# A change to a kernel

A Trainium2 kernel in Tile for eight cores. Each change is traced through the code before it is run; then its result is given, and at the end why.

## The inputs

From the reference program:

~~~python
kernel_name = 'mk_flamingo_gated_d1_seqx_r4_2f8323'
~~~

The reference program's inputs, by name, type and shape, before any split over the cores:

~~~text
x: bfloat16 [16, 128, 1024]
ctx_4096: bfloat16 [16, 128, 1024]
g_xattn: bfloat16 [1]
g_ffn: bfloat16 [1]
L0_xattn_Wq: bfloat16 [1024, 1024]
L0_xattn_bq: bfloat16 [1024]
L0_xattn_Wk: bfloat16 [1024, 1024]
L0_xattn_bk: bfloat16 [1024]
L0_ffn_A_w: bfloat16 [512, 1024]
L0_ffn_B_w: bfloat16 [1024, 512]
L0_ffn_Wq_w: bfloat16 [16, 1024]
L0_ffn_keys: bfloat16 [64, 16]
~~~

## The kernel

This version passes the check below.

~~~python
import concourse.bass as bass
from concourse import mybir
from concourse.libnrt import (
    PhysicalAddress,
    get_dma_mask_from_physical,
    logical_to_physical_core_id,
)
from concourse.masks import make_identity
BF = mybir.dt.bfloat16
F32 = mybir.dt.float32
AF = mybir.ActivationFunctionType
OP = mybir.AluOpType
AX = mybir.AxisListType
EPS = 1e-5
NEG = -3.0e38
ALL8 = ("core_a", "core_b", "hbm")
def input_shard_spec():
    return {
        "x": (ALL8, None, None),
        "ctx_4096": (ALL8, None, None),
        "L0_xattn_Wq": (None, ("core_a", "core_b")),
        "L0_xattn_Wk": (None, "hbm"),
        "L0_ffn_A_w": (ALL8, None),
        "L0_ffn_B_w": (ALL8, None),
    }
def _to_rank0(arm):
    rank = arm.logical % 8
    me = int(arm) % 128
    dst = logical_to_physical_core_id(arm.logical - rank, arm.node_id_4, trn_type="TRN2")
    pa = PhysicalAddress.from_phys(dst)
    return rank, pa, get_dma_mask_from_physical(me, dst)
def kernel(tc, ins, outs):
    nc = tc.nc
    x, ctx = ins["x"], ins["ctx_4096"]
    Wq, Wk = ins["L0_xattn_Wq"], ins["L0_xattn_Wk"]
    bq = ins["L0_xattn_bq"]
    A, B = ins["L0_ffn_A_w"], ins["L0_ffn_B_w"]
    Wr, keys = ins["L0_ffn_Wq_w"], ins["L0_ffn_keys"]
    gx, gf = ins["g_xattn"], ins["g_ffn"]
    out = outs[0]
    GROUPS = [list(range(8))]
    RUNS = [((1, 6), (6, 8)), ((1, 6), (6, 8)), ((1, 3), (3, 6), (6, 8)), ((4, 6), (1, 4), (6, 8))]
    with (
        tc.sbuf_pool(name="main", bufs=1) as sb,
        tc.sbuf_pool(name="work", bufs=2) as wk,
        tc.psum_pool(name="ps", bufs=4) as ps,
        tc.psum_pool(name="acc", bufs=1) as pacc,
    ):
        mall = [sb.tile([128, 8, 514], BF, name=f"mall{c}") for c in range(2)]
        wall_a = sb.tile([128, 8, 512], BF, name="wall_a")
        wall_b = sb.tile([128, 8, 512], BF, name="wall_b")
        gat = [
            [sb.tile([128, hi - lo, 512], BF, name=f"gat{p}_{lo}") for lo, hi in RUNS[p]] for p in range(4)
        ]
        wq_sb = sb.tile([128, 8, 256], BF, name="wq_sb")
        wk_sb = [sb.tile([128, 8, 256], BF, name=f"wk_sb{c}") for c in range(2)]
        bq_sb = sb.tile([128, 8], BF, name="bq_sb")
        xs = [sb.tile([128, 1024], BF, name=f"xs{b}") for b in range(2)]
        cs = [sb.tile([128, 1024], BF, name=f"cs{b}") for b in range(2)]
        a_sb = sb.tile([64, 1024], BF, name="a_sb")
        b_sb = sb.tile([128, 512], BF, name="b_sb")
        wr_sb = sb.tile([16, 1024], BF, name="wr_sb")
        key_sb = sb.tile([64, 16], BF, name="key_sb")
        g_sb = sb.tile([128, 2], BF, name="g_sb")
        wq_v = Wq.rearrange("(p k) c -> p k c", k=8)
        wk_v = Wk.rearrange("(p k) c -> p k c", k=8)
        for i in range(2):
            ks = slice(4 * i, 4 * i + 4)
            nc.sync.dma_start(wk_sb[0][:, ks, :], wk_v[:, ks, 0:256])
            nc.scalar.dma_start(wq_sb[:, ks, :], wq_v[:, ks, :])
        nc.scalar.dma_start(bq_sb[:], bq.rearrange("(p k) -> p k", k=8))
        nc.sync.dma_start(xs[0][:], x[0])
        nc.scalar.dma_start(xs[1][:], x[1])
        nc.sync.dma_start(wk_sb[1][:], wk_v[:, :, 256:512])
        nc.scalar.dma_start(wr_sb[:], Wr[:, :])
        nc.scalar.dma_start(key_sb[:], keys[:, :])
        nc.scalar.preload_act_table_set("natural_log_exp_and_others")
        warm = sb.tile([128, 512], BF, name="warm")
        nc.vector.memset(warm[:], 0.0)
        eps_t = sb.tile([128, 1], F32, name="eps_t")
        nc.vector.memset(eps_t[:], EPS)
        ident = sb.tile([128, 128], BF, name="ident")
        make_identity(nc, ident[:])
        x2p = [[pacc.tile([128, 512], F32, name=f"x2_{b}{h}") for h in range(2)] for b in range(2)]
        with tc.collective(
            replica_groups=GROUPS,
            shared_outs=[t[:] for t in (*mall, wall_a, wall_b, *(t for g in gat for t in g))],
            sems=14,
        ) as cc:
            s_m, s_wa, s_wb = cc.sems[0:2], cc.sems[2], cc.sems[3]
            s_g = [cc.sems[4:6], cc.sems[6:8], cc.sems[8:11], cc.sems[11:14]]
            def keep_warm(n, pw=None):
                pw = pw or ps.tile([128, 512], F32, name="pw", tag="ps")
                for _ in range(n):
                    nc.tensor.matmul(pw[:], warm[:, 0:128], warm[:], start=True, stop=True)
            def m_piece(c):
                mine = sb.tile([128, 514], BF, name=f"mine{c}")
                pm = x2p[c]
                pu = ps.tile([128, 2], F32, name=f"pu{c}", tag="ps")
                for k in range(8):
                    for i in range(2):
                        nc.tensor.matmul(
                            pm[i][:, 0:256], wq_sb[:, k, i * 128 : (i + 1) * 128], wk_sb[c][:, k, :],
                            start=(k == 0), stop=(k == 7),
                        )
                for y in range(2):
                    for k in range(8):
                        nc.tensor.matmul(
                            pu[:, y : y + 1], wk_sb[c][:, k, y * 128 : (y + 1) * 128], bq_sb[:, k : k + 1],
                            start=(k == 0), stop=(k == 7),
                        )
                if c:
                    nc.vector.tensor_copy(mine[:, 0:256], pm[0][:, 0:256])
                else:
                    nc.scalar.copy(mine[:, 0:256], pm[0][:, 0:256])
                nc.scalar.copy(mine[:, 256:512], pm[1][:, 0:256])
                nc.scalar.mul(mine[:, 512:514], pu[:], 1.0 / 32)
                inc = cc.remote_dma_broadcast_einops(mall[c][:], mine[:], remote_sem=s_m[c], repeat="R p f -> S p R f")
                cc.wait_inc(s_m[c], inc, acquire=[mall[c][:]])
            xnT = sb.tile([128, 8, 2, 128], BF, name="xnT")
            rstd1 = [sb.tile([128, 1], F32, name=f"rstd1_{b}") for b in range(2)]
            h1 = [sb.tile([128, 1], F32, name=f"hl_{b}") for b in range(2)]
            st1 = [sb.tile([128, 2, 6], F32, name=f"st{b}") for b in range(2)]
            mv1 = [sb.tile([128, 2], F32, name=f"mv{b}") for b in range(2)]
            xn = [sb.tile([128, 1024], BF, name=f"xn{b}") for b in range(2)]
            def ln1_stats(b, h):
                nc.vector.bn_stats(st1[b][:, h, :], xs[b][:, h * 512 : (h + 1) * 512])
            def ln1_rstd(b):
                nc.vector.bn_aggr(mv1[b][:], st1[b][:].rearrange("p a b -> p (a b)"))
                ln = wk.tile([128, 1], F32, name="ln")
                nc.scalar.activation(ln[:], mv1[b][:, 1:2], AF.Ln, bias=eps_t[:])
                nc.scalar.activation(rstd1[b][:], ln[:], AF.Exp, scale=-0.5)
                nc.scalar.mul(h1[b][:], ln[:], 0.5)
            def ln1_xn(b):
                nc.vector.tensor_scalar(xn[b][:], xs[b][:], mv1[b][:, 0:1], rstd1[b][:], OP.subtract, OP.mult)
            def xn_trans(b):
                px = [ps.tile([128, 4, 128], BF, name=f"px{j}", tag="ps") for j in range(2)]
                for k in range(8):
                    nc.tensor.transpose(px[k // 4][:, k % 4, :], xn[b][:, k * 128 : (k + 1) * 128], ident[:])
                nc.vector.tensor_copy(xnT[:, 0:4, b, :], px[0][:])
                nc.scalar.copy(xnT[:, 4:8, b, :], px[1][:])
            wm_a = sb.tile([128, 512], BF, name="wm_a")
            wm_b = sb.tile([128, 512], BF, name="wm_b")
            asum = sb.tile([64, 1], F32, name="asum")
            ac = sb.tile([64, 1024], BF, name="ac")
            def a_center():
                nc.vector.reduce_sum(asum[:], a_sb[:], axis=AX.X)
                nc.vector.tensor_scalar(asum[:], asum[:], 1.0 / 1024, None, OP.mult)
                nc.vector.tensor_scalar(ac[:], a_sb[:], asum[:], None, OP.subtract)
            def a_share():
                pa = ps.tile([128, 8, 64], BF, name="pa", tag="ps")
                for k in range(8):
                    nc.tensor.transpose(pa[:, k, :], ac[:, k * 128 : (k + 1) * 128], ident[:64, :64])
                nc.vector.tensor_copy(wm_a[:], pa[:].rearrange("p k n -> p (k n)"))
                inc = cc.remote_dma_broadcast_einops(wall_a[:], wm_a[:], remote_sem=s_wa, repeat="R p f -> S p R f")
                cc.wait_inc(s_wa, inc, acquire=[wall_a[:]])
            def b_share():
                pb = ps.tile([128, 4, 128], BF, name="pb", tag="ps")
                for k in range(4):
                    nc.tensor.transpose(pb[:, k, :], b_sb[:, k * 128 : (k + 1) * 128], ident[:])
                nc.scalar.copy(wm_b[:], pb[:].rearrange("p k n -> p (k n)"))
            def b_send():
                inc = cc.remote_dma_broadcast_einops(wall_b[:], wm_b[:], remote_sem=s_wb, repeat="R p f -> S p R f")
                cc.wait_inc(s_wb, inc, acquire=[wall_b[:]])
            gT = sb.tile([128, 8, 256], BF, name="gT")
            uf = [sb.tile([128, 2, 2], F32, name=f"uf{c}") for c in range(2)]
            flip = [0]
            def g_tile(h, yy, b, act=None):
                c, y2 = divmod(yy, 2)
                pg = ps.tile([128, 128], F32, name="pg", tag="ps")
                for k in range(8):
                    ab, i = divmod(k, 2)
                    c0 = i * 256 + y2 * 128
                    nc.tensor.matmul(
                        pg[:], mall[c][:, ab * 2 + h, c0 : c0 + 128], xnT[:, k, b, :],
                        start=(k == 0), stop=(k == 7),
                    )
                dst = gT[:, h * 4 + yy, b * 128 : (b + 1) * 128]
                flip[0] ^= 1
                if act is not None:
                    flip[0] = act
                if flip[0]:
                    nc.scalar.activation(dst, pg[:], AF.Identity, bias=uf[c][:, h, y2 : y2 + 1], scale=1.0 / 32)
                else:
                    nc.vector.tensor_scalar(dst, pg[:], 1.0 / 32, uf[c][:, h, y2 : y2 + 1], OP.mult, OP.add)
            T = [dict(), dict()]
            cT = sb.tile([128, 8, 2, 128], BF, name="cT")
            def c_trans(b):
                T[b]["pc"] = pc = [ps.tile([128, 4, 128], BF, name=f"pc{j}", tag="ps") for j in range(2)]
                for k in range(8):
                    nc.tensor.transpose(pc[k // 4][:, k % 4, :], cs[b][:, k * 128 : (k + 1) * 128], ident[:])
            def c_evac(b):
                nc.vector.tensor_copy(cT[:, 0:4, b, :], T[b]["pc"][0][:])
                nc.scalar.copy(cT[:, 4:8, b, :], T[b]["pc"][1][:])
            tg = sb.tile([128, 2], F32, name="tg")
            tgr = [sb.tile([128, 1], F32, name=f"tgr{b}") for b in range(2)]
            def gates_exp():
                nc.vector.tensor_scalar(tg[:], g_sb[:], 40.0, None, OP.min)
                nc.scalar.activation(tg[:], tg[:], AF.Exp, scale=2.0)
            def gates():
                nc.vector.tensor_scalar(tg[:], tg[:], 1.0, None, OP.add)
                nc.vector.reciprocal(tg[:], tg[:])
                nc.vector.tensor_scalar(tg[:], tg[:], -2.0, 1.0, OP.mult, OP.add)
                for b in range(2):
                    nc.vector.tensor_scalar(tgr[b][:], tg[:, 0:1], rstd1[b][:], None, OP.mult)
                nc.vector.tensor_scalar(tg[:, 1:2], tg[:, 1:2], 2.0, None, OP.mult)
            rsum = sb.tile([16, 1], F32, name="rsum")
            wrc = sb.tile([16, 1024], BF, name="wrc")
            keyT = sb.tile([16, 64], BF, name="keyT")
            wrT = sb.tile([128, 8, 64], BF, name="wrT")
            def router_sum():
                nc.scalar.activation(wrc[:], wr_sb[:], AF.Identity, accum_out=rsum[:])
            def router_weights():
                nc.vector.tensor_scalar(rsum[:], rsum[:], 1.0 / 1024, None, OP.mult)
                nc.vector.tensor_scalar(wrc[:], wr_sb[:], rsum[:], None, OP.subtract)
            def router_keys():
                pk = ps.tile([16, 64], BF, name="pk", tag="ps")
                nc.tensor.transpose(pk[:], key_sb[:], ident[:64, :64])
                nc.vector.tensor_copy(keyT[:], pk[:])
            def router_weights_mm():
                pr = ps.tile([128, 8, 64], F32, name="pr", tag="ps")
                for k in range(8):
                    nc.tensor.matmul(pr[:, k, :], wrc[:, k * 128 : (k + 1) * 128], keyT[:], start=True, stop=True)
                nc.scalar.copy(wrT[:], pr[:])
            def scores(b):
                d = T[b]
                d["pS"] = pS = ps.tile([128, 128], F32, name="pS", tag="ps")
                for n, k in enumerate((0, 4, 1, 5, 2, 6, 3, 7)):
                    nc.tensor.matmul(
                        pS[:], gT[:, k, b * 128 : (b + 1) * 128], cT[:, k, b, :], start=(n == 0), stop=(n == 7)
                    )
            def row_max(b):
                T[b]["nmx"] = nmx = wk.tile([128, 1], F32, name="nmx")
                nc.vector.reduce_max(nmx[:], T[b]["pS"][:], axis=AX.X, negate=True)
            def softmax(b):
                d = T[b]
                nmx = d["nmx"]
                P = wk.tile([128, 128], F32, name="P")
                rs = wk.tile([128, 1], F32, name="rs")
                nc.scalar.activation(P[:], d["pS"][:], AF.Exp, bias=nmx[:], accum_out=rs[:])
                ri = wk.tile([128, 1], F32, name="ri")
                nc.vector.reciprocal(ri[:], rs[:])
                d["Pn"] = Pn = [wk.tile([128, 128], BF, name=f"Pn{j}") for j in range(2)]
                nc.vector.tensor_scalar(Pn[0][:], P[:], ri[:], tgr[b][:], OP.mult, OP.mult)
                nc.vector.tensor_scalar(Pn[1][:], P[:], ri[:], tg[:, 0:1], OP.mult, OP.mult)
            def x_part(b):
                for h in range(2):
                    nc.tensor.matmul(
                        x2p[b][h][:], ident[:], xs[b][:, h * 512 : (h + 1) * 512],
                        start=True, stop=False, skip_group_check=True,
                    )
            def p_trans(b):
                d = T[b]
                d["PT"] = PT = [wk.tile([128, 128], BF, name=f"PT{j}") for j in range(2)]
                for j in range(2):
                    pT = ps.tile([128, 128], BF, name="pT", tag="ps")
                    nc.tensor.transpose(pT[:], d["Pn"][j][:], ident[:])
                    if b:
                        nc.vector.tensor_copy(PT[j][:], pT[:])
                    else:
                        nc.scalar.copy(PT[j][:], pT[:])
            def y_mm(b):
                d = T[b]
                d["yT"] = yT = wk.tile([128, 8, 128], BF, name="yT")
                for h in range(2):
                    pt = ps.tile([128, 4, 128], F32, name="pt", tag="ps")
                    for k in range(4):
                        c0 = (h * 4 + k) * 128
                        if h:
                            nc.tensor.matmul(pt[:, k, :], ident[:], xnT[:, 4 + k, b, :], start=True, stop=False)
                        nc.tensor.matmul(pt[:, k, :], cs[b][:, c0 : c0 + 128], d["PT"][0][:], start=not h, stop=True)
                    hs = slice(h * 4, h * 4 + 4)
                    if h:
                        nc.scalar.copy(yT[:, hs, :], pt[:])
                    else:
                        nc.vector.tensor_tensor(yT[:, hs, :], pt[:], xnT[:, hs, b, :], OP.add)
            def x2_mm(b):
                for h in range(2):
                    nc.tensor.matmul(
                        x2p[b][h][:], T[b]["PT"][1][:], cs[b][:, h * 512 : (h + 1) * 512],
                        start=False, stop=True, skip_group_check=True,
                    )
            def stats2(b):
                d = T[b]
                st2 = wk.tile([128, 2, 6], F32, name="st2")
                for h in range(2):
                    nc.vector.bn_stats(st2[:, h, :], x2p[b][h][:])
                mv2 = wk.tile([128, 2], F32, name="mv2")
                ln2 = wk.tile([128, 1], F32, name="ln2")
                d["f"] = f = wk.tile([128, 1], F32, name="f")
                nc.vector.bn_aggr(mv2[:], st2[:].rearrange("p a b -> p (a b)"))
                nc.scalar.activation(ln2[:], mv2[:, 1:2], AF.Ln, bias=eps_t[:])
                nc.scalar.activation(f[:], ln2[:], AF.Exp, scale=-0.5, bias=h1[b][:])
            def router_mm(b):
                d = T[b]
                d["pR"] = pR = ps.tile([128, 64], F32, name="pR", tag="ps")
                for k in range(8):
                    nc.tensor.matmul(pR[:], d["yT"][:, k, :], wrT[:, k, :], start=(k == 0), stop=(k == 7))
            def top16(b):
                d = T[b]
                pR, f = d["pR"], d["f"]
                m8 = wk.tile([128, 2, 8], F32, name="m8")
                r2 = wk.tile([128, 64], F32, name="r2")
                d["r3"] = r3 = wk.tile([128, 64], F32, name="r3")
                d["nb"] = nb = wk.tile([128, 1], F32, name="nb")
                nc.vector.max(m8[:, 0, :], pR[:])
                nc.vector.match_replace(r2[:], m8[:, 0, :], pR[:], NEG)
                nc.vector.max(m8[:, 1, :], r2[:])
                nc.vector.tensor_scalar(nb[:], m8[:, 0, 0:1], f[:], -1.0, OP.mult, OP.mult)
                nc.vector.match_replace(r3[:], m8[:, 1, :], r2[:], NEG)
            def zmm(b):
                d = T[b]
                d["pz"] = pz = ps.tile([128, 64, 8], F32, name="pz", tag="ps")
                for k in range(8):
                    nc.tensor.matmul(
                        pz[:].rearrange("p e r -> p (e r)"), d["yT"][:, k, :], wall_a[:, :, k * 64 : (k + 1) * 64],
                        start=(k == 0), stop=(k == 7),
                    )
            def gate(b):
                d = T[b]
                f = d["f"]
                f2 = wk.tile([128, 1], F32, name="f2")
                e = wk.tile([128, 64], F32, name="e")
                nc.scalar.activation(e[:], d["pR"][:], AF.Exp, bias=d["nb"][:], scale=f[:])
                nc.scalar.mul(f2[:], f[:], tg[:, 1:2])
                ge = wk.tile([128, 64], F32, name="ge")
                gs = wk.tile([128, 1], F32, name="gs")
                nc.vector.scalar_tensor_tensor(ge[:], d["r3"][:], -1.0e38, e[:], OP.is_lt, OP.mult, accum_out=gs[:])
                ge2 = wk.tile([128, 64], F32, name="ge2")
                nc.scalar.mul(ge2[:], ge[:], f2[:])
                gi = wk.tile([128, 1], F32, name="gi")
                nc.vector.reciprocal(gi[:], gs[:])
                d["zg"] = zg = [wk.tile([128, 32, 8], BF, name=f"zg{j}") for j in range(2)]
                for j in range(2):
                    es = slice(32 * j, 32 * j + 32)
                    nc.vector.scalar_tensor_tensor(
                        zg[j][:], d["pz"][:, es, :], gi[:],
                        ge2[:, es].unsqueeze(2).to_broadcast([128, 32, 8]), OP.mult, OP.mult,
                    )
            def gate_trans(b):
                d = T[b]
                d["zT"] = zT = [wk.tile([128, 2, 128], BF, name=f"zT{j}") for j in range(2)]
                for j in range(2):
                    pq = ps.tile([128, 2, 128], BF, name="pq", tag="ps")
                    zf = d["zg"][j][:].rearrange("p e r -> p (e r)")
                    for k in range(2):
                        nc.tensor.transpose(pq[:, k, :], zf[:, k * 128 : (k + 1) * 128], ident[:])
                    if j:
                        nc.vector.tensor_copy(zT[j][:], pq[:])
                    else:
                        nc.scalar.copy(zT[j][:], pq[:])
            def final(b, h):
                d = T[b]
                p = 2 * b + h
                for k in range(4):
                    nc.tensor.matmul(
                        x2p[b][h][:], d["zT"][k // 2][:, k % 2, :],
                        wall_b[:, 4 * h : 4 * h + 4, k * 128 : (k + 1) * 128],
                        start=False, stop=(k == 3), skip_group_check=True,
                    )
                r = sb.tile([128, 512], BF, name=f"res{p}")
                d[f"res{h}"] = r
                if b and h:
                    nc.vector.tensor_copy(r[:], x2p[b][h][:])
                else:
                    nc.scalar.copy(r[:], x2p[b][h][:])
                for arm in tc.SwitchCoreId([mybir.EngineType.Pool]):
                    rank, pa_, mask = _to_rank0(arm)
                    if rank:
                        g = next(i for i, (lo, hi) in enumerate(RUNS[p]) if lo <= rank < hi)
                        cc.remote_dma(
                            gat[p][g][:, rank - RUNS[p][g][0], :], r[:], remote_sem=s_g[p][g],
                            pid=pa_.pnc, routing_id=pa_.rid, dma_engine_mask=mask,
                        )
                    else:
                        for (lo, hi), sem, t in zip(RUNS[p], s_g[p], gat[p]):
                            total = 0
                            for q in range(lo, hi):
                                src = logical_to_physical_core_id(arm.logical + q, arm.node_id_4, trn_type="TRN2")
                                total += bin(get_dma_mask_from_physical(src, int(arm) % 128)).count("1")
                            cc.wait_inc(sem, total, acquire=[t[:]])
            ov = out.rearrange("(r b) t d -> b t r d", b=2)
            def store(b, h):
                p, hs = 2 * b + h, slice(h * 512, (h + 1) * 512)
                (nc.scalar if p == 3 else nc.sync).dma_start(out[b][:, hs], T[b][f"res{h}"][:])
                for (lo, hi), t in zip(RUNS[p], gat[p]):
                    nc.sync.dma_start(ov[b, :, lo:hi, hs], t[:], cond=(pid == 0), bounds_check="skip_entire_dma")
            L0 = ((0, 0), (1, 0), (0, 1), (1, 1))
            L1 = ((0, 2), (1, 2), (0, 3), (1, 3))
            with tc.manual_schedule():
                keep_warm(7)
                ln1_stats(0, 0)
                ln1_stats(0, 1)
                m_piece(0)
                nc.gpsimd.memset(a_sb[0:1, 0:1], 0.0)
                nc.gpsimd.memset(b_sb[0:1, 0:1], 0.0)
                nc.sync.dma_start(a_sb[:], A[:, :])
                nc.sync.dma_start(b_sb[:], B[:, :])
                nc.sync.dma_start(g_sb[:, 0:1], gx[:].partition_broadcast(128))
                nc.sync.dma_start(g_sb[:, 1:2], gf[:].partition_broadcast(128))
                pid = nc.sync.partition_id()
                ln1_rstd(0)
                router_sum()
                ln1_xn(0)
                ln1_stats(1, 0)
                ln1_stats(1, 1)
                router_keys()
                m_piece(1)
                for b in range(2):
                    nc.gpsimd.memset(cs[b][0:1, 0:1], 0.0)
                    nc.sync.dma_start(cs[b][:], ctx[b])
                ln1_rstd(1)
                xn_trans(0)
                router_weights()
                ln1_xn(1)
                nc.vector.tensor_copy(uf[0][:], mall[0][:, 0:2, 512:514])
                router_weights_mm()
                g_tile(*L0[0], 0, 0)
                xn_trans(1)
                g_tile(*L0[1], 0, 1)
                a_center()
                g_tile(*L0[2], 0, 1)
                g_tile(*L0[3], 0, 1)
                gates_exp()
                g_tile(*L0[0], 1, 1)
                g_tile(*L0[1], 1, 0)
                a_share()
                b_share()
                b_send()
                gates()
                g_tile(*L0[2], 1, 0)
                nc.vector.tensor_copy(uf[1][:], mall[1][:, 0:2, 512:514])
                g_tile(*L0[3], 1, 1)
                g_tile(*L1[0], 0, 0)
                c_trans(0)
                c_evac(0)
                g_tile(*L1[1], 0, 1)
                g_tile(*L1[2], 0, 0)
                g_tile(*L1[3], 0, 0)
                scores(0)
                row_max(0)
                softmax(0)
                x_part(0)
                g_tile(*L1[0], 1, 1)
                c_trans(1)
                p_trans(0)
                c_evac(1)
                g_tile(*L1[1], 1, 1)
                y_mm(0)
                x2_mm(0)
                router_mm(0)
                stats2(0)
                top16(0)
                zmm(0)
                gate(0)
                g_tile(*L1[2], 1, 1)
                g_tile(*L1[3], 1, 0)
                scores(1)
                row_max(1)
                gate_trans(0)
                softmax(1)
                x_part(1)
                final(0, 0)
                p_trans(1)
                y_mm(1)
                x2_mm(1)
                router_mm(1)
                store(0, 0)
                stats2(1)
                final(0, 1)
                zmm(1)
                top16(1)
                gate(1)
                store(0, 1)
                gate_trans(1)
                final(1, 0)
                final(1, 1)
                store(1, 0)
                store(1, 1)
~~~

## The check

Each version is built for the chip and then run in the instruction-level simulator with its race detector on. The run must end, and the outputs must be finite and agree with the reference within bounds. A version can fail by a data race, a semaphore race, a deadlock, NaN or inf, wrong values, a read of memory that it has not written, or a refusal by the build. The simulator fills memory that was never written with NaN and refuses most reads of bytes that still belong to an earlier tile. Tile gives a tile its slot at its first write; tiles of one tag take their slots in the order in which the code first writes them, while other ready work may be reordered; a deadlock over slots is found when the kernel is built. The race detector takes semaphore waits and drains, with what follows from them, as order. Queue order serves between TensorE's matmuls and transposes, except in the row-tile case below; on another engine it does not order a compute instruction's write after an earlier compute instruction's read, whatever the distance. It also counts as data races, when nothing orders them, two engines on one PSUM bank and 32-partition quadrant, reads included; two matmuls from different row tiles of one tiling mode into one bank and quadrant; and two Pool instructions in which different Q7 cores both read or both write the same 16 partitions, the cores being counted from each operand's start partition. A wait on an engine's compute instruction covers its earlier compute instructions. Most reads of SBUF or PSUM bytes last written under another tensor's name are refused, padding included.

## Change 1, to the kernel above

~~~diff
--- before.py
+++ after.py
@@ -70,10 +70,10 @@
             nc.scalar.dma_start(wq_sb[:, ks, :], wq_v[:, ks, :])
         nc.scalar.dma_start(bq_sb[:], bq.rearrange("(p k) -> p k", k=8))
         nc.sync.dma_start(xs[0][:], x[0])
+        nc.scalar.dma_start(wr_sb[:], Wr[:, :])
+        nc.scalar.dma_start(key_sb[:], keys[:, :])
         nc.scalar.dma_start(xs[1][:], x[1])
         nc.sync.dma_start(wk_sb[1][:], wk_v[:, :, 256:512])
-        nc.scalar.dma_start(wr_sb[:], Wr[:, :])
-        nc.scalar.dma_start(key_sb[:], keys[:, :])
         nc.scalar.preload_act_table_set("natural_log_exp_and_others")
         warm = sb.tile([128, 512], BF, name="warm")
         nc.vector.memset(warm[:], 0.0)
@@ -93,16 +93,17 @@
                 pw = pw or ps.tile([128, 512], F32, name="pw", tag="ps")
                 for _ in range(n):
                     nc.tensor.matmul(pw[:], warm[:, 0:128], warm[:], start=True, stop=True)
-            def m_piece(c):
+            def m_mm(c, k0, k1):
+                for k in range(k0, k1):
+                    for i in range(2):
+                        nc.tensor.matmul(
+                            x2p[c][i][:, 0:256], wq_sb[:, k, i * 128 : (i + 1) * 128], wk_sb[c][:, k, :],
+                            start=(k == 0), stop=(k == 7),
+                        )
+            def m_send(c):
                 mine = sb.tile([128, 514], BF, name=f"mine{c}")
                 pm = x2p[c]
                 pu = ps.tile([128, 2], F32, name=f"pu{c}", tag="ps")
-                for k in range(8):
-                    for i in range(2):
-                        nc.tensor.matmul(
-                            pm[i][:, 0:256], wq_sb[:, k, i * 128 : (i + 1) * 128], wk_sb[c][:, k, :],
-                            start=(k == 0), stop=(k == 7),
-                        )
                 for y in range(2):
                     for k in range(8):
                         nc.tensor.matmul(
@@ -164,15 +165,19 @@
                 cc.wait_inc(s_wb, inc, acquire=[wall_b[:]])
             gT = sb.tile([128, 8, 256], BF, name="gT")
             uf = [sb.tile([128, 2, 2], F32, name=f"uf{c}") for c in range(2)]
-            flip = [0]
+            flip, spare = [0], [0]
             def g_tile(h, yy, b, act=None):
                 c, y2 = divmod(yy, 2)
-                pg = ps.tile([128, 128], F32, name="pg", tag="ps")
+                if b:
+                    spare[0] ^= 1
+                    pg = x2p[1][spare[0]][:, 0:128]
+                else:
+                    pg = ps.tile([128, 128], F32, name="pg", tag="ps")[:]
                 for k in range(8):
                     ab, i = divmod(k, 2)
                     c0 = i * 256 + y2 * 128
                     nc.tensor.matmul(
-                        pg[:], mall[c][:, ab * 2 + h, c0 : c0 + 128], xnT[:, k, b, :],
+                        pg, mall[c][:, ab * 2 + h, c0 : c0 + 128], xnT[:, k, b, :],
                         start=(k == 0), stop=(k == 7),
                     )
                 dst = gT[:, h * 4 + yy, b * 128 : (b + 1) * 128]
@@ -180,9 +185,9 @@
                 if act is not None:
                     flip[0] = act
                 if flip[0]:
-                    nc.scalar.activation(dst, pg[:], AF.Identity, bias=uf[c][:, h, y2 : y2 + 1], scale=1.0 / 32)
+                    nc.scalar.activation(dst, pg, AF.Identity, bias=uf[c][:, h, y2 : y2 + 1], scale=1.0 / 32)
                 else:
-                    nc.vector.tensor_scalar(dst, pg[:], 1.0 / 32, uf[c][:, h, y2 : y2 + 1], OP.mult, OP.add)
+                    nc.vector.tensor_scalar(dst, pg, 1.0 / 32, uf[c][:, h, y2 : y2 + 1], OP.mult, OP.add)
             T = [dict(), dict()]
             cT = sb.tile([128, 8, 2, 128], BF, name="cT")
             def c_trans(b):
@@ -194,16 +199,17 @@
                 nc.scalar.copy(cT[:, 4:8, b, :], T[b]["pc"][1][:])
             tg = sb.tile([128, 2], F32, name="tg")
             tgr = [sb.tile([128, 1], F32, name=f"tgr{b}") for b in range(2)]
-            def gates_exp():
-                nc.vector.tensor_scalar(tg[:], g_sb[:], 40.0, None, OP.min)
+            def gates():
+                two = sb.tile([128, 2], F32, name="two")
+                nc.gpsimd.memset(two[:], -2.0)
+                nc.gpsimd.tensor_scalar(tg[:], g_sb[:], 40.0, None, OP.min)
                 nc.scalar.activation(tg[:], tg[:], AF.Exp, scale=2.0)
-            def gates():
-                nc.vector.tensor_scalar(tg[:], tg[:], 1.0, None, OP.add)
-                nc.vector.reciprocal(tg[:], tg[:])
-                nc.vector.tensor_scalar(tg[:], tg[:], -2.0, 1.0, OP.mult, OP.add)
+                nc.gpsimd.tensor_scalar(tg[:], tg[:], 1.0, None, OP.add)
+                nc.gpsimd.tensor_tensor(tg[:], two[:], tg[:], OP.divide)
+                nc.gpsimd.tensor_scalar(tg[:], tg[:], 1.0, None, OP.add)
                 for b in range(2):
-                    nc.vector.tensor_scalar(tgr[b][:], tg[:, 0:1], rstd1[b][:], None, OP.mult)
-                nc.vector.tensor_scalar(tg[:, 1:2], tg[:, 1:2], 2.0, None, OP.mult)
+                    nc.gpsimd.tensor_scalar(tgr[b][:], tg[:, 0:1], rstd1[b][:], None, OP.mult)
+                nc.gpsimd.tensor_scalar(tg[:, 1:2], tg[:, 1:2], 2.0, None, OP.mult)
             rsum = sb.tile([16, 1], F32, name="rsum")
             wrc = sb.tile([16, 1024], BF, name="wrc")
             keyT = sb.tile([16, 64], BF, name="keyT")
@@ -311,11 +317,13 @@
             def zmm(b):
                 d = T[b]
                 d["pz"] = pz = ps.tile([128, 64, 8], F32, name="pz", tag="ps")
-                for k in range(8):
-                    nc.tensor.matmul(
-                        pz[:].rearrange("p e r -> p (e r)"), d["yT"][:, k, :], wall_a[:, :, k * 64 : (k + 1) * 64],
-                        start=(k == 0), stop=(k == 7),
-                    )
+                for e0 in (0, 4):
+                    for k in range(8):
+                        nc.tensor.matmul(
+                            pz[:, e0 * 8 : e0 * 8 + 32, :].rearrange("p e r -> p (e r)"),
+                            d["yT"][:, k, :], wall_a[:, e0 : e0 + 4, k * 64 : (k + 1) * 64],
+                            start=(k == 0), stop=(k == 7),
+                        )
             def gate(b):
                 d = T[b]
                 f = d["f"]
@@ -389,9 +397,10 @@
             L1 = ((0, 2), (1, 2), (0, 3), (1, 3))
             with tc.manual_schedule():
                 keep_warm(7)
+                m_mm(0, 0, 8)
                 ln1_stats(0, 0)
                 ln1_stats(0, 1)
-                m_piece(0)
+                m_send(0)
                 nc.gpsimd.memset(a_sb[0:1, 0:1], 0.0)
                 nc.gpsimd.memset(b_sb[0:1, 0:1], 0.0)
                 nc.sync.dma_start(a_sb[:], A[:, :])
@@ -403,71 +412,72 @@
                 router_sum()
                 ln1_xn(0)
                 ln1_stats(1, 0)
+                m_mm(1, 0, 6)
+                xn_trans(0)
                 ln1_stats(1, 1)
-                router_keys()
-                m_piece(1)
+                m_mm(1, 6, 8)
+                m_send(1)
                 for b in range(2):
                     nc.gpsimd.memset(cs[b][0:1, 0:1], 0.0)
                     nc.sync.dma_start(cs[b][:], ctx[b])
                 ln1_rstd(1)
-                xn_trans(0)
                 router_weights()
                 ln1_xn(1)
+                router_keys()
                 nc.vector.tensor_copy(uf[0][:], mall[0][:, 0:2, 512:514])
+                g_tile(*L0[0], 0, 0)
+                g_tile(*L0[1], 0, 1)
+                xn_trans(1)
+                a_center()
+                gates()
+                g_tile(*L0[2], 0, 1)
                 router_weights_mm()
-                g_tile(*L0[0], 0, 0)
-                xn_trans(1)
-                g_tile(*L0[1], 0, 1)
-                a_center()
-                g_tile(*L0[2], 0, 1)
                 g_tile(*L0[3], 0, 1)
-                gates_exp()
                 g_tile(*L0[0], 1, 1)
-                g_tile(*L0[1], 1, 0)
                 a_share()
                 b_share()
                 b_send()
-                gates()
-                g_tile(*L0[2], 1, 0)
                 nc.vector.tensor_copy(uf[1][:], mall[1][:, 0:2, 512:514])
-                g_tile(*L0[3], 1, 1)
                 g_tile(*L1[0], 0, 0)
+                g_tile(*L1[1], 0, 1)
                 c_trans(0)
                 c_evac(0)
-                g_tile(*L1[1], 0, 1)
-                g_tile(*L1[2], 0, 0)
+                g_tile(*L1[2], 0, 1)
                 g_tile(*L1[3], 0, 0)
+                g_tile(*L0[1], 1, 1)
                 scores(0)
                 row_max(0)
                 softmax(0)
                 x_part(0)
-                g_tile(*L1[0], 1, 1)
+                g_tile(*L0[2], 1, 1)
+                g_tile(*L0[3], 1, 1)
+                p_trans(0)
                 c_trans(1)
-                p_trans(0)
+                y_mm(0)
                 c_evac(1)
-                g_tile(*L1[1], 1, 1)
-                y_mm(0)
                 x2_mm(0)
                 router_mm(0)
                 stats2(0)
                 top16(0)
                 zmm(0)
                 gate(0)
+                g_tile(*L1[0], 1, 1)
+                g_tile(*L1[1], 1, 1)
                 g_tile(*L1[2], 1, 1)
+                gate_trans(0)
                 g_tile(*L1[3], 1, 0)
+                final(0, 0)
                 scores(1)
                 row_max(1)
-                gate_trans(0)
                 softmax(1)
                 x_part(1)
-                final(0, 0)
+                final(0, 1)
+                store(0, 0)
                 p_trans(1)
                 y_mm(1)
                 x2_mm(1)
                 router_mm(1)
-                store(0, 0)
                 stats2(1)
-                final(0, 1)
                 zmm(1)
                 top16(1)
                 gate(1)
~~~

### Trace

1. Hunks in order.
 - `wr_sb` and `key_sb` loads move ahead of `xs[1]` on the scalar queue.
 - `m_piece` splits into `m_mm(c, k0, k1)` (banks `x2p[c]`) and `m_send(c)` (`pu`, `mine`, `s_m[c]`).
 - `g_tile` with b=1 now writes `x2p[1][spare][:, 0:128]`; b=0 still uses tag "ps". `pg` is now an AP.
 - `gates_exp` and the old `gates` merge into one `gates` on Pool plus one ACT Exp, with new SBUF tile `two` [128,2] F32.
 - `zmm` becomes two groups of 256 columns, e0 = 0 and 4.
 - The schedule is reordered: `xn_trans(0)` inside the M(1) matmuls, `gates` earlier, the b=1 tiles later, `final(0,1)` before `store(0,0)`.

2. Load order. `wr_sb` is first read in `router_sum`, `key_sb` in `router_keys`, `xs[1]` in `ln1_stats(1, 0)`. All three loads are still issued above those reads, and the destination tiles are distinct. Nothing else writes them.

3. Split M matmuls. For c=0, `m_mm(0, 0, 8)` covers k=0..7: start at k=0, stop at k=7. For c=1, trips 0..5 then 6..7 give the same flags. Does `xn_trans(0)` in between disturb the open groups in `x2p[1][0]` and `x2p[1][1]`? Its transposes write `px0`, `px1` of tag "ps". The pools hold 4 + 4 banks, each accumulator its own bank, and a start clears only its own 2 KiB bank (the Trainium skill, PSUM page). The open sums survive, and `m_send(1)` copies them after k=7.

4. `xn_trans(0)` inputs: `ln1_xn(0)` and `ident` stand earlier. `xnT[:, :, 0, :]` is written before the first b=0 `g_tile`. `ln1_stats(1, 1)` queues on VectorE behind the `px0` evacuation, which waits for the M(1) matmuls of k=0..5; those need only `wq_sb` and `wk_sb[1]`, both loads. No cycle.

5. Borrowed `x2p[1]` banks. Do b=1 tiles collide with M(1) or the residual sum? The b=1 calls run L0[0] (spare 1), L0[1] (0), L0[2] (1), L0[3] (0), L1[0] (1), L1[1] (0), L1[2] (1), L1[3] (0). The first comes after `m_send(1)`, which reads `pm[0]` on VectorE and `pm[1]` on ScalarE; the matmul's write after that read is on a tracked tile, so Tile makes it wait. Each tile from the third on waits on its bank's evacuation two tiles earlier in the same way. The last, `g_tile(*L1[3], 1, 0)`, stands before `x_part(1)`, whose `start=True` over 512 columns clears and rewrites the whole bank. From there to `final(1, *)` only `start=False` matmuls hit it. So the sum for b=1 is never cleared midway.

6. `x2p[0]`: `m_send(0)` evacuates it, then `x_part(0)`, `x2_mm(0)`, `final(0, *)`. b=0 tiles stay in tag "ps", so no start falls inside that sum. `stats2(0)` reads before `final(0, 0)` in program order.

7. Coverage of `gT`. b=0: L0[0..3] and L1[0..3] all precede `scores(0)`. b=1: all eight in step 5 precede `scores(1)`. `uf[0]` is copied before the first L0 tile, `uf[1]` before `g_tile(*L1[0], 0, 0)`. `xn_trans(1)` precedes the first b=1 tile. `c_evac(1)` precedes `scores(1)`.

8. Slots of tag "ps", four. The tightest stretch: pT0 and pT1 of `p_trans(0)` are evacuated at once; then pc0, pc1 stay live through `y_mm(0)`, which takes pt0 and pt1. That is 4 live, with pt0 and pt1 able to take the slots of pT0 and pT1. `c_evac(1)` then frees two before `router_mm(0)` takes pR. pR and pz live until `gate(0)`; no b=1 tile draws from the tag meanwhile. `gate_trans(0)` then takes two, `scores(1)` one. In the tail pS, pT0, pT1, pt0, pt1, pR, pz, pq, pq: never above four. Early part: pw, pu0, px0, px1, pu1, pk, pg, pg, px0, px1, pg, pr, pg, pa, pb, each evacuated by its own function. No slot cycle.

9. `gates` arithmetic. min(g,40); Exp with scale 2 is at most e^80, about 5.5e34, finite in fp32; +1; `two / tg` with `two` = -2; +1 gives 1 - 2/(e^{2g}+1), which is tanh(g), as before. `tgr[b]` multiplies by `rstd1[b]`; both come from `ln1_rstd`, already above. tg[:,1] is doubled after. Consumers `softmax(0)` and `gate(0)` come later.

10. Legality and ordering on Pool. All operands are SBUF, so the ban on PSUM is respected. Can consecutive Pool instructions race across Q7 cores? All operands start at partition 0 over 128 partitions, so core k always handles the same 16; the a_sb and cs memsets touch partition 0, also core 0. Tile orders the in-place chain on tracked tiles, across ACT too. Does Pool accept `OP.divide` in a tensor_tensor? The Trainium skill does not say; no printed line forbids it. `two` is memset before its read, and takes 8 bytes before padding.

11. Could Pool's wait for ACT tie a cross-core knot? ACT's Exp sits behind tiles needing `mall[0]`. Every core issues `m_send(0)` and `m_send(1)` before `gates`, and neither depends on `wall_a` or `wall_b`. The `a_share` and `b_send` sends come after on every core. No circle.

12. `zmm`: output column is rank*64 + j, that is e*8+r with ranks 0-3 filling e 0..31. e0=0 writes `pz[:, 0:32, :]` from `wall_a[:, 0:4, ...]`, 256 columns; e0=4 writes `pz[:, 32:64, :]` from ranks 4..7. Does the second start destroy the first half? It clears bits, not data, and the first group has finished at k=7. Values hold.

13. Router chain: `router_weights` (wrc), `router_keys` (keyT), `router_weights_mm`, then `router_mm(0)`. Order holds.

14. Tail: `final(0, 1)` now precedes `store(0, 0)`. The store reads `res0` and the `gat[0]` tiles acquired in `final(0, 0)`, which are separate from `res1` and `gat[1]`. Sends use `s_g[p][g]` with unchanged totals. Rank 0's Pool waits for peers, whose sends wait on nothing from rank 0 that comes later.

15. Weighing: no fault found. The riskiest new access is the b=1 use of `x2p[1]`, closed by `g_tile(*L1[3], 1, 0)` standing before `x_part(1)` with its `start=True`. What doubt remains is the Pool divide. The version is expected to pass.

Verdict before the run: it passes the check (chance of passing: 86 in 100).

### Result

The version was refused by the build.

~~~text
AssertionError: tensor_tensor on nc.gpsimd: divide with in0 dt.float32, in1 dt.float32 and out dt.float32 has no Pool-engine datapath: with a floating-point out the Pool engine runs only pow, or add, subtract and mult on floating-point inputs (neuron-cc: NCC_IBIR766 "the Pool engine only supports pow/add/subtract/mult for float TensorTensor", or NCC_IXCG966 / NCC_IXCG083 when in0 is a 32- or 64-bit integer); use nc.vector.tensor_tensor
~~~

## Trying a fix

The message refuses a `tensor_tensor` on `nc.gpsimd` whose operation is divide and whose in0, in1 and out are float32. With a floating-point out, Pool runs only pow, or add, subtract and mult on floating-point inputs. The one such call is `nc.gpsimd.tensor_tensor(tg[:], two[:], tg[:], OP.divide)` in `gates`; `two` and `tg` are both `F32`. Change 1 set it off when it replaced the VectorE `reciprocal` by a quotient on Pool. Step 10 of the trace asked about this operation and left it open. A repair must supply -2/tg without a Pool divide. `nc.vector.reciprocal` served on this tile before the change, and a Pool mult by `two` then restores the quotient. The other Pool calls in `gates` are `memset` and `tensor_scalar`, with no divide, so they stay.

~~~diff
--- before.py
+++ after.py
@@ -206,5 +206,6 @@
                 nc.scalar.activation(tg[:], tg[:], AF.Exp, scale=2.0)
                 nc.gpsimd.tensor_scalar(tg[:], tg[:], 1.0, None, OP.add)
-                nc.gpsimd.tensor_tensor(tg[:], two[:], tg[:], OP.divide)
+                nc.vector.reciprocal(tg[:], tg[:])
+                nc.gpsimd.tensor_tensor(tg[:], two[:], tg[:], OP.mult)
                 nc.gpsimd.tensor_scalar(tg[:], tg[:], 1.0, None, OP.add)
                 for b in range(2):
~~~

The float32 mult is among the operations that the message allows on Pool, and -2 times the reciprocal, plus 1, is again tanh. The tile goes from Pool to VectorE and back, which Tile orders. VectorE now waits for the Exp on ScalarE, but nothing before that Exp needs a later VectorE instruction, so no circle forms. No slot or byte is added. The main risk is a fault elsewhere in the reordered schedule, which the build refusal hid. Chance of passing: 85 in 100.

The patched version passed the check.

The run confirms that the build accepts the patched `gates` and that the whole reordered version passes the check; it was not run on a chip. It does not show whether any hunk would pass alone. The patch cures the fault for the check: the refused operation is gone and the formula stays. It gives up one part of the change, since the `gates` chain again makes a step on VectorE between two Pool instructions.

## Why change 1 failed

The message gives the rule that decides the case: for a `tensor_tensor` with a floating-point output, Pool has a narrower set of ALU operations than the enum `OP` offers, and a quotient is outside it. Before the change the quotient was taken on VectorE, and that protected these lines. The build stops on the assertion, so the failing version is never simulated and its values are never examined.

On a chip. The build refuses this version, so no program exists and nothing reaches a chip.

The trace in hindsight. Step 10 met the deciding line and asked "Does Pool accept `OP.divide` in a tensor_tensor?", then closed it with "no printed line forbids it". Absence of a prohibition was taken as permission, and step 15 kept it only as remaining doubt. The printed code gave a hint: the passing kernel's gate chain put its quotient through `nc.vector.reciprocal`, and it has no Pool arithmetic to serve as precedent for a divide.

Step 8's early list matches the order of the calls, and so does its tail list of nine tiles. Its clause "each evacuated by its own function" does not hold for pw, which nothing reads; that slot is free once the warm-up matmuls end, so no slot cycle follows.

Step 14's "Rank 0's Pool waits for peers" is false: `cc.wait_inc` as called here executes nothing and holds no engine. Later accesses to the acquired `gat` tiles wait for the count, which here are the `nc.sync` stores that read them. The step's conclusion stands.

Step 9's arithmetic is right, though the failing version never runs it. The riskiest access named in step 15, the b=1 use of `x2p[1]`, is not the fault; the patched version keeps it and passes.

To carry over. When a change moves float arithmetic from VectorE to Pool, check each ALU operation of every `tensor_tensor` against what Pool can run: by the message, `pow`, add, subtract and mult, but no divide.
